# A change to a kernel

A Trainium2 kernel in raw Bass. Each change is traced through the code before it is run; then its result is given, and at the end why.

## The inputs

From the reference program:

~~~python
kernel_name = 'mk_prb_d1_jaxref_r4_7a048c'
~~~

The reference program's inputs, by name, type and shape:

~~~text
L0_attn_x: float32 [16, 512, 256]
L0_attn_w_down_q: float32 [128, 256]
L0_attn_w_down_kv: float32 [128, 256]
L0_attn_w_up_q: float32 [1024, 128]
L0_attn_w_up_k: float32 [1024, 128]
L0_attn_w_up_v: float32 [1024, 128]
L0_attn_w_out: float32 [256, 1024]
L0_attn_ln_scale: float32 [256]
L0_attn_ln_bias: float32 [256]
L0_ffn_centroids: float32 [8, 256]
L0_ffn_ln_g: float32 [256]
L0_ffn_ln_b: float32 [256]
L0_ffn_w1: float32 [8, 256, 1024]
L0_ffn_b1: float32 [8, 1024]
L0_ffn_w2: float32 [8, 1024, 256]
L0_ffn_b2: float32 [8, 256]
~~~

## The kernel

This version passes the check below. Parts that the changes do not touch are left out, as marked.

~~~python
from contextlib import ExitStack
import numpy as np
import concourse.bass as bass
from concourse import mybir
F32 = mybir.dt.float32
F32R = mybir.dt.float32r
I32 = mybir.dt.int32
ACT = mybir.ActivationFunctionType
ALU = mybir.AluOpType
AX = mybir.AxisListType
RADD = bass.bass_isa.ReduceOp.add
P = 128
S = 512
D = 256
KD = D // P
H = 16
DH = 64
L = 128
PAIRS = H // 2
TQ = S // P
E = 8
FF = 1024
NF = FF // P
EPS = 1e-5
SCALE = 1.0 / 8.0
BIG = -3.0e38
SHIFTS = [28, 25, 22, 19, 16, 13, 10, 7, 4, 1, 0]
CANDS = 7
MROWS = 2 * TQ
def layer_norm_stage(nc, t, a, B):
    sem = {}
    with ExitStack() as c:
        def sb(name, shape, dt=F32):
            return c.enter_context(nc.sbuf_tensor(name, shape, dt))
        for n in (*(f"{w}{k}" for w in ("x_loaded", "stored") for k in range(4)), "stats_ready", "aggr_ready", "rows_ready", "z_ready", "base_ready",
                  "zt_full", "norm_ready", "score_full", "score_copied", "tile_full", "tile_copied", "pool_step", "passed"):
            sem[n] = c.enter_context(nc.semaphore("ln_" + n))
        GB = min(4, B)
        x = sb("ln_x", [P, GB, TQ, D])
        st = sb("ln_stats", [P, GB, TQ, 6])
        mv = sb("ln_mv", [P, GB, TQ, 2])
        tmp = sb("ln_tmp", [P, 8, GB, TQ])
        rows = sb("ln_rows", [P, 3, GB, TQ])
        zb = sb("ln_zb", [P, GB, TQ, 2 * D])
        normT = sb("ln_normT", [P, 2, KD, S])
        scoreT = sb("ln_scoreT", [E, 2, S])
        ps_z = c.enter_context(nc.psum_tensor("ln_ps_z", [P, 2, KD, S], F32))
        ps_s = c.enter_context(nc.psum_tensor("ln_ps_s", [E, 2, S], F32))
        ps_t = c.enter_context(nc.psum_tensor("ln_ps_t", [P, 2, S], F32))
        raw = {n: sb("raw_" + n, s) for n, s in
               (("wq", [P, 2, H * DH]), ("wk", [P, 2, H * DH]), ("wv", [P, H * DH]), ("wd", [P, KD, 2, L]))}
        loads = [
            (raw["wq"][:], a["wq"]), (raw["wk"][:], a["wk"]), (raw["wv"][:], a["wv"]),
            (raw["wd"][:, :, 0], a["wdqT"].rearrange("(k p) l -> p k l", p=P)),
            (raw["wd"][:, :, 1], a["wdkvT"].rearrange("(k p) l -> p k l", p=P)),
            (t["wo"][:], a["woT"].rearrange("(h p) d -> p h d", p=P)),
            (t["cos"][:], a["cos"]), (t["sin"][:], a["sin"]), (t["own"][:], a["own_tile"]),
            (t["gb"][:, 0], a["attn_g"]), (t["gb"][:, 1], a["attn_b"]),
        ]
        weights_loaded, weights_rounded, weights_split = [
            c.enter_context(nc.semaphore("weights_" + n)) for n in ("loaded", "rounded", "split")]
        block = c.enter_context(nc.Block())
        ROWS0, SLOT0 = GB, 2
        @block.sync
        def _(sp):
            with sp.Fori(0, B // GB) as i:
                for k in range(GB):
                    sp.wait_ge(sem["base_ready"], GB * i + k + 1)
                    sp.wait_ge(sem["z_ready"], GB * i + k + 1)
                    sp.dma_start(x[:, k], t["x"][GB * i + k].rearrange("(t p) d -> p t d", p=P)).then_inc(sem[f"x_loaded{k}"], 16)
                for k in range(GB):
                    sp.wait_ge(sem["z_ready"], GB * i + k + 1 + ROWS0)
                    sp.wait_ge(sem["base_ready"], GB * i + k + 1 + ROWS0)
                    sp.dma_start(t["rows_by_seq"][GB * i + k], zb[:, k]).then_inc(sem[f"stored{k}"], 16)
            for k in range(GB):
                sp.wait_ge(sem[f"stored{k}"], 16 * (B // GB) + 16)
        @block.vector
        def _(dve):
            with dve.Fori(0, B // GB) as i:
                for k in range(GB):
                    dve.wait_ge(sem[f"x_loaded{k}"], 16 * i + 16)
                    for q in range(TQ):
                        last = nc.vector.bn_stats(st[:, k, q], x[:, k, q])
                last.then_inc(sem["stats_ready"], 1)
                dve.wait_ge(sem["stats_ready"], i + 1)
                dve.sem_inc(sem["passed"], 1)
                for k in range(GB):
                    for q in range(TQ):
                        last = nc.vector.bn_aggr(mv[:, k, q], st[:, k, q])
                last.then_inc(sem["aggr_ready"], 1)
                dve.wait_ge(sem["rows_ready"], i + 1)
                for k in range(GB):
                    dve.wait_ge(sem[f"stored{k}"], 16 * i + 16)
                    for q in range(TQ):
                        last = nc.vector.tensor_scalar(zb[:, k, q, 0:D], x[:, k, q], mv[:, k, q, 0:1],
                                                       rows[:, 0, k, q:q + 1], ALU.subtract, ALU.mult)
                    last.then_inc(sem["z_ready"], 1)
                for k in range(GB + 1):
                    if k < GB:
                        dve.wait_ge(sem["score_full"], GB * i + k + 1 + SLOT0)
                        nc.vector.tensor_copy(scoreT[:, k % 2], ps_s[:, k % 2]).then_inc(sem["score_copied"], 1)
                    if k:
                        j = k - 1
                        dve.wait_ge(sem["tile_full"], GB * i + j + 1)
                        nc.vector.tensor_copy(
                            t["scores"][:, :, bass.ds((GB * i + j) * TQ, TQ)],
                            ps_t[:, j % 2, 0:TQ * E].rearrange("p (t e) -> p e t", e=E)).then_inc(sem["tile_copied"], 1)
            dve.wait_ge(weights_loaded, 16 * len(loads))
            names = ("wq", "wk", "wv", "wd")
            for name in names:
                nc.vector.tensor_copy(t[name][:, 0], raw[name][:]).then_inc(weights_rounded, 1)
            for n, name in enumerate(names):
                dve.wait_ge(weights_rounded, n + 1)
                nc.vector.tensor_tensor(t[name][:, 1], raw[name][:], t[name][:, 0].bitcast(F32), ALU.subtract).then_inc(weights_split, 1)
        @block.gpsimd
        def _(pool):
            nc.gpsimd.memset(tmp[:, 7], -0.5).then_inc(sem["pool_step"], 1)
            pool.sem_inc(sem["base_ready"], ROWS0)
            pool.sem_inc(sem["z_ready"], ROWS0)
            for k in range(GB):
                pool.sem_inc(sem[f"stored{k}"], 16)
            with pool.Fori(0, B // GB) as i:
                pool.wait_ge(sem["aggr_ready"], i + 1)
                mean = mv[:, :, :, 0]
                var = mv[:, :, :, 1]
                steps = [
                    lambda: nc.gpsimd.tensor_scalar(tmp[:, 0], var, EPS, None, ALU.add),
                    lambda: nc.gpsimd.tensor_tensor(tmp[:, 1], tmp[:, 0], tmp[:, 7], ALU.pow),
                    lambda: nc.gpsimd.tensor_tensor(tmp[:, 2], var, tmp[:, 1], ALU.mult),
                    lambda: nc.gpsimd.tensor_tensor(tmp[:, 3], tmp[:, 2], tmp[:, 1], ALU.mult),
                    lambda: nc.gpsimd.tensor_scalar(tmp[:, 4], tmp[:, 3], EPS, None, ALU.add),
                    lambda: nc.gpsimd.tensor_tensor(tmp[:, 5], tmp[:, 4], tmp[:, 7], ALU.pow),
                    lambda: nc.gpsimd.tensor_tensor(rows[:, 0], tmp[:, 5], tmp[:, 1], ALU.mult),
                    lambda: nc.gpsimd.tensor_scalar(rows[:, 1], tmp[:, 1], 2.0, 1.0, ALU.mult, ALU.add),
                    lambda: nc.gpsimd.tensor_tensor(tmp[:, 6], mean, tmp[:, 1], ALU.mult),
                ]
                for j, step in enumerate(steps):
                    pool.wait_ge(sem["pool_step"], 9 * i + j + 1)
                    pool.sem_inc(sem["passed"], 1)
                    step().then_inc(sem["pool_step"], 1)
                pool.wait_ge(sem["pool_step"], 9 * i + 10)
                pool.sem_inc(sem["passed"], 1)
                nc.gpsimd.tensor_scalar(rows[:, 2], tmp[:, 6], -2.0, None, ALU.mult).then_inc(sem["rows_ready"], 1)
        @block.scalar
        def _(act):
            for dst, src in loads:
                act.dma_start(dst, src).then_inc(weights_loaded, 16)
            with act.Fori(0, B // GB) as i:
                act.wait_ge(sem["rows_ready"], i + 1)
                for j in range(GB + 1):
                    if j < GB:
                        act.wait_ge(sem[f"stored{j}"], 16 * i + 16)
                        for q in range(TQ):
                            last = nc.scalar.activation(zb[:, j, q, D:2 * D], x[:, j, q], ACT.Identity,
                                                        bias=rows[:, 2, j, q:q + 1], scale=rows[:, 1, j, q:q + 1])
                        last.then_inc(sem["base_ready"], 1)
                    if j:
                        k = j - 1
                        act.wait_ge(sem["zt_full"], GB * i + k + 1)
                        act.wait_ge(sem["score_full"], GB * i + k + 1)
                        for kd in range(KD):
                            last = nc.scalar.activation(normT[:, k % 2, kd], ps_z[:, k % 2, kd], ACT.Identity,
                                                        bias=t["ffn_b"][:, kd:kd + 1], scale=t["ffn_g"][:, kd:kd + 1])
                        last.then_inc(sem["norm_ready"], 1)
        @block.tensor
        def _(pe):
            for name in ("norm_ready", "score_copied", "tile_copied", "score_full"):
                pe.sem_inc(sem[name], SLOT0)
            with pe.Fori(0, B // GB) as i:
                for j in range(GB + 2):
                    if j < GB:
                        n = GB * i + j
                        pe.wait_ge(sem["z_ready"], n + 1 + ROWS0)
                        pe.wait_ge(sem["norm_ready"], n + 1)
                        for kd in range(KD):
                            for q in range(TQ):
                                last = nc.tensor.transpose(ps_z[:, j % 2, kd, q * P:(q + 1) * P],
                                                           zb[:, j, q, kd * P:(kd + 1) * P], t["ident"][:])
                        last.then_inc(sem["zt_full"], 1)
                    if 0 <= j - 1 < GB:
                        k = j - 1
                        n = GB * i + k
                        pe.wait_ge(sem["norm_ready"], n + 1 + SLOT0)
                        pe.wait_ge(sem["score_copied"], n + 1)
                        for kd in range(KD):
                            last = nc.tensor.matmul(ps_s[:, k % 2], t["centT"][:, kd], normT[:, k % 2, kd],
                                                    start=(kd == 0), stop=(kd == KD - 1))
                        last.then_inc(sem["score_full"], 1)
                    if 0 <= j - 2 < GB:
                        k = j - 2
                        n = GB * i + k
                        pe.wait_ge(sem["score_copied"], n + 1 + SLOT0)
                        pe.wait_ge(sem["tile_copied"], n + 1)
                        pe.sem_inc(sem["passed"], 1)
                        for q in range(TQ):
                            last = nc.tensor.transpose(ps_t[:, k % 2, q * E:(q + 1) * E],
                                                       scoreT[:, k % 2, q * P:(q + 1) * P], t["ident"][0:E, 0:E])
                        last.then_inc(sem["tile_full"], 1)
def attention_stage(nc, t, a, B):
    R = F32R
    NT = B * S // P
    C = B * S // E
    assert B == 2 * E
    with ExitStack() as c:
        def sb(name, shape, dt=F32):
            return c.enter_context(nc.sbuf_tensor("at_" + name, shape, dt))
        def sem(name):
            return c.enter_context(nc.semaphore("at_" + name))
        wq, wk, wv, wd, wo, cos, sin, own, gb = [t[n] for n in ("wq", "wk", "wv", "wd", "wo", "cos", "sin", "own", "gb")]
        zr = sb("zr", [P, TQ, D])
        h32 = sb("h32", [P, 2, S])
        hs = sb("hs", [P, 2, KD, S], R)
        cl = sb("cl", [P, 2, 2, S], R)
        V = sb("V", [P, TQ, H * DH])
        rot = sb("rot", [P, 4, S])
        qr = sb("qr", [P, S])
        kr = sb("kr", [P, S])
        kA = sb("kA", [P, 2, 2, S], R)
        kB = sb("kB", [P, 2, 2, S], R)
        qC = sb("qC", [P, 2, 2, S], R)
        qD = sb("qD", [P, 2, 2, S], R)
        mx = sb("mx", [P, MROWS])
        probs = sb("probs", [P, 2, TQ, 2, S])
        psum_k = sb("psum_k", [P, 2, S])
        den_t = sb("den_t", [P, S])
        rec_col = sb("rec_col", [P, S // 32])
        rec = sb("rec", [P, S])
        oT = sb("oT", [P, PAIRS, S])
        v = sb("rt_v", [P, NT])
        avail = sb("rt_avail", [P, NT])
        pen = sb("rt_pen", [P, NT])
        w = sb("rt_work", [P, 10, NT])
        ge = sb("rt_ge", [P, CANDS, NT])
        cand = sb("rt_cand", [P, CANDS], I32)
        cur = sb("rt_cur", [P, 2], I32)
        step = sb("rt_step", [P, 1], I32)
        cnt = sb("rt_cnt", [P, CANDS])
        tot = sb("rt_tot", [P, CANDS])
        flags = sb("rt_flags", [P, CANDS])
        one = sb("rt_one", [P, 8])
        nrem = sb("rt_nrem", [P, 2])
        pos = sb("rt_pos", [P, NT])
        posi = sb("rt_posi", [P, NT], I32)
        ring = [c.enter_context(nc.psum_tensor(f"at_ring{i}", [P, 2, S], F32)) for i in range(2)]
        mb = c.enter_context(nc.psum_tensor("at_maxima", [P, 2, S], F32))
        po = c.enter_context(nc.psum_tensor("at_out", [P, S], F32))
        xb = c.enter_context(nc.psum_tensor("at_mixed", [P, S], F32))
        ring_full, ring_read = sem("ring_full"), sem("ring_read")
        x_full, x_read = sem("x_full"), sem("x_read")
        m_full, m_read = sem("m_full"), sem("m_read")
        mt_full, m_rows = sem("mt_full"), sem("m_rows")
        pv_full, o_done = sem("pv_full"), sem("o_done")
        out_full, out_done = sem("out_full"), sem("out_done")
        qr_ready, kr_ready = sem("qr_ready"), sem("kr_ready")
        hi_ready, kb_ready = sem("hi_ready"), sem("kb_ready")
        alo_ready, qlo_ready = sem("alo_ready"), sem("qlo_ready")
        summed = sem("summed")
        rec_step = sem("rec_step")
        h32_ready, hhi_ready, hlo_ready = sem("h32_ready"), sem("hhi_ready"), sem("hlo_ready")
        c32_ready, chi_ready, clo_ready = sem("c32_ready"), sem("chi_ready"), sem("clo_ready")
        z_loaded, res_loaded, res_stored, reload = sem("z_loaded"), sem("res_loaded"), sem("res_stored"), sem("reload")
        rt_step, rt_asked, rt_count, rt_total, rt_list, rt_rows, rt_scattered = [
            sem("rt_" + n) for n in ("step", "asked", "count", "total", "list", "rows", "scattered")]
        start = sem("start")
        PV0, SUM0, O0, OUT0, STORED0 = 2, 6, 1, 1, 16
        PER_SEQ = TQ + PAIRS * TQ + 2
        def ring_local(b, kind, p=0, kt=0):
            last = isinstance(b, int) and b == B - 1
            if kind == "V":
                return kt
            if kind == "z":
                return TQ + 5 * TQ
            if kind == "c":
                return TQ + 6 * TQ + 1
            return TQ + TQ * p + kt + (0 if last else (p >= 5) + (p >= 6))
        def ring_at(b, kind, p=0, kt=0):
            return 2 + PER_SEQ * b + ring_local(b, kind, p, kt)
        def x_order(kind):
            order = []
            for p in range(PAIRS):
                order += [("den", p - 1)] if p else []
                order += [(w, p + 2) for w in ("qA", "qB", "kA", "kB")] if p + 2 < PAIRS or kind != "odd_last" else []
                order += [("list", j) for j in range(2) if LIST_AT.get((kind, j)) == p]
            return order + [("den", PAIRS - 1)]
        LIST_AT = {("odd", 0): 4, ("odd", 1): 5, ("even_last", 1): 0}
        KINDS = ("even", "odd", "even_last", "odd_last")
        X = {kind: {u: n for n, u in enumerate(x_order(kind))} for kind in KINDS}
        X_EVEN, X_ODD, X_EVEN_LAST = [len(X[kind]) for kind in KINDS[:3]]
        def x_uses(i, odd, last):
            before = 8 + (X_EVEN + X_ODD) * i + ((X_EVEN_LAST if last else X_EVEN) if odd else 0)
            return before, ("odd" if odd else "even") + ("_last" if last else "")
        def x_at(xs, use):
            return xs[0] + X[xs[1]][use]
        ROUNDS = len(SHIFTS)
        SUMS = ROUNDS + 2
        assert SUMS - 1 == PAIRS + LIST_AT["odd", 0]
        def each_pair(engine, body):
            with engine.Fori(0, E - 1) as i:
                body(i, 0, False)
                body(i, 1, False)
            body(E - 1, 0, True)
            body(E - 1, 1, True)
        WHAT = {"qA": (wq, 0, 0), "qB": (wq, 1, 0), "kA": (wk, 0, 1), "kB": (wk, 1, 1)}
        block = c.enter_context(nc.Block())
        @block.sync
        def _(sp):
            def load_z(b):
                sp.dma_start(zr[:], t["rows_by_seq"][b][:, :, 0:D]).then_inc(z_loaded, 16)
            def body(i, odd, last_two):
                b, last = 2 * i + odd, last_two and odd == 1
                if not last:
                    sp.wait_ge(res_stored, 16 * b + STORED0)
                    sp.sem_inc(reload, 1)
                    load_z(b + 1)
                    sp.wait_ge(ring_full, ring_at(b, "z") + 1)
                else:
                    sp.wait_ge(res_stored, 16 * b + STORED0)
                sp.sem_inc(reload, 1)
                sp.dma_start(zr[:], t["rows_by_seq"][b][:, :, D:2 * D]).then_inc(res_loaded, 16)
                sp.wait_ge(out_done, b + 1 + OUT0)
                sp.dma_start(t["rows_by_seq"][b][:, :, D:2 * D], zr[:]).then_inc(res_stored, 16)
            load_z(0)
            sp.wait_ge(ring_full, 1)
            sp.sem_inc(res_stored, STORED0)
            each_pair(sp, body)
            sp.wait_ge(res_stored, 16 * B + STORED0)
        @block.tensor
        def _(pe):
            T = nc.tensor
            def mm3(dst, w, x, first, last):
                T.matmul(dst, w[0], x[0], start=first, stop=False)
                T.matmul(dst, w[0], x[1], start=False, stop=False)
                return T.matmul(dst, w[1], x[0], start=False, stop=last)
            def ring_slot(n, local):
                if not (isinstance(n, int) and n < 2):
                    pe.wait_ge(ring_read, n - 1)
                return ring[local % 2]
            def transpose_z(b, n):
                pe.wait_ge(z_loaded, 16 * b + 16)
                slot = ring_slot(n, 0)
                for kd in range(KD):
                    for q in range(TQ):
                        last = T.transpose(slot[:, kd, q * P:(q + 1) * P], zr[:, q, kd * P:(kd + 1) * P], t["ident"][:])
                last.then_inc(ring_full, 1)
            def latents(b, n):
                pe.wait_ge(hlo_ready, b + 1)
                pe.wait_ge(hhi_ready, b + 1)
                slot = ring_slot(n, 1)
                for w in range(2):
                    for kd in range(KD):
                        last = mm3(slot[:, w], [wd[:, i, kd, w] for i in range(2)], [hs[:, i, kd] for i in range(2)],
                                   kd == 0, kd == KD - 1)
                last.then_inc(ring_full, 1)
            def values(b):
                for kt in range(TQ):
                    slot = ring_slot(ring_at(b, "V", 0, kt), kt)
                    for n in range(2):
                        last = mm3(slot[:, n], [cl[:, i, 1, kt * P:(kt + 1) * P] for i in range(2)],
                                   [wv[:, i, n * S:(n + 1) * S] for i in range(2)], True, True)
                    last.then_inc(ring_full, 1)
            def project(n, what, p, seq):
                if n is not None:
                    pe.wait_ge(x_read, n)
                if p % PAIRS == 0 and what == "qA":
                    pe.wait_ge(clo_ready, seq + 1)
                    pe.wait_ge(chi_ready, seq + 1)
                w, swap, which = WHAT[what]
                cols = slice((p % PAIRS) * P, (p % PAIRS + 1) * P)
                mm3(xb[:], [w[:, i, swap, cols] for i in range(2)], [cl[:, i, which] for i in range(2)],
                    True, True).then_inc(x_full, 1)
            def maxima(g, p, j, b=None):
                par, head = p % 2, j // 2
                if not (isinstance(g, int) and g == 0 and j == 0):
# ... lines 374 to 380 left out
                for i in range(2):
                    q = 2 * (j % 2) + i
                    last = T.matmul(mb[:, i], qC[:, par, head, q * P:(q + 1) * P], kA[:, par, head], start=True, stop=True)
                last.then_inc(m_full, 1)
            def maxima_rows(g):
                pe.wait_ge(m_read, 4 * g + 4)
                T.transpose(mb[0:MROWS, 0, 0:P], mx[:], t["ident"][:]).then_inc(mt_full, 1)
            def scores(b, g, p, kt):
# ... lines 389 to 396 left out
                for head in range(2):
                    T.matmul(slot[:, head], kA[:, par, head, keys], qC[:, par, head], start=True, stop=False)
                    last = T.matmul(slot[:, head], kB[0:DH + MROWS, par, head, keys], qD[0:DH + MROWS, par, head],
                                    start=False, stop=True)
                last.then_inc(ring_full, 1)
            def times_v(b, g, p, kt):
# ... lines 403 to 411 left out
            def denominators(xs, g, p):
                pe.wait_ge(x_read, x_at(xs, ("den", p)))
                pe.wait_ge(summed, 3 * g + 3 + SUM0)
                for head in range(2):
                    last = T.matmul(xb[head * DH:(head + 1) * DH], t["ones"][:, 0:DH], psum_k[:, head], start=True, stop=True)
                last.then_inc(x_full, 1)
            def earlier(xs, e, j):
                pe.wait_ge(x_read, x_at(xs, ("list", j)))
                pe.wait_ge(rt_list, 2 * e + (1 if xs[1] == "even_last" else j + 1))
                T.matmul(xb[:, 0:NT], t["before"][:], w[:, 8 + j], start=True, stop=True)
                T.matmul(xb[:, NT:2 * NT], t["ones"][:], w[:, 8 + j], start=True, stop=True).then_inc(x_full, 1)
            def out_pair(b, p):
                pe.wait_ge(o_done, PAIRS * b + p + 1 + O0)
                for q in range(TQ):
                    last = T.matmul(mb[:, q // 2, (q % 2) * D:(q % 2 + 1) * D], oT[:, p, q * P:(q + 1) * P], wo[:, p],
                                    start=(p == 0 and q % 2 == 0), stop=(p == PAIRS - 1), skip_group_check=True)
                if p == PAIRS - 1:
                    last.then_inc(out_full, 1)
            def body(i, odd, last_two):
                b, last = 2 * i + odd, last_two and odd == 1
                xs = x_uses(i, odd, last_two)
                values(b)
                for p in range(PAIRS):
                    g = PAIRS * b + p
                    prev = (b, g - 1, p - 1)
                    ahead = not last or p + 2 < PAIRS
                    nxt = not last or p + 1 < PAIRS
                    def proj(what):
                        if ahead:
                            project(x_at(xs, (what, p + 2)), what, p + 2, b + (p + 2) // PAIRS)
                    def mxs(j):
                        if nxt:
                            maxima(g + 1, p + 1, j, b)
                    if p:
                        times_v(*prev, 0)
                        times_v(*prev, 1)
                    scores(b, g, p, 0)
                    scores(b, g, p, 1)
                    if p:
                        denominators(xs, g - 1, p - 1)
                    mxs(0)
                    proj("qA")
                    if p:
                        times_v(*prev, 2)
                    mxs(1)
                    proj("qB")
                    scores(b, g, p, 2)
                    mxs(2)
                    proj("kA")
                    if p:
                        times_v(*prev, 3)
                    mxs(3)
                    scores(b, g, p, 3)
                    proj("kB")
                    if nxt:
                        maxima_rows(g + 1)
                    if p == 4 and not last:
                        transpose_z(b + 1, ring_at(b, "z"))
                    if p == 5 and not last:
                        latents(b + 1, ring_at(b, "c"))
                    for j in range(2):
                        if LIST_AT.get((xs[1], j)) == p:
                            earlier(xs, i, j)
                g = PAIRS * b + PAIRS - 1
                pe.wait_ge(m_rows, g + 1 if last else g + 2)
                for p in range(PAIRS - 2):
                    out_pair(b, p)
                for kt in range(TQ):
                    times_v(b, g, PAIRS - 1, kt)
                denominators(xs, g, PAIRS - 1)
                for p in (PAIRS - 2, PAIRS - 1):
                    out_pair(b, p)
# ... lines 484 to 491 left out
            maxima_rows(0)
            each_pair(pe, body)
        @block.scalar
        def _(act):
            A = nc.scalar
# ... lines 497 to 530 left out
            def rounded_k(p):
                par = p % 2
                for head in range(2):
                    last = A.copy(kB[0:DH, par, head], kr[head * DH:(head + 1) * DH])
                last.then_inc(kb_ready, 1)
            def exps(b, g, p, kt):
# ... lines 537 to 541 left out
                A.activation(probs[:, p % 2, kt], ring[ring_local(b, "S", p, kt) % 2][:], ACT.Exp, scale=SCALE).then_inc(ring_read, 1)
            def body(i, odd, last_two):
                b, last = 2 * i + odd, last_two and odd == 1
                xs = x_uses(i, odd, last_two)
                for kt in range(TQ):
                    n = ring_at(b, "V", 0, kt)
                    act.wait_ge(ring_full, n + 1)
                    if kt == 0:
                        act.wait_ge(pv_full, PAIRS * b + PV0)
                    A.copy(V[:, kt].rearrange("p (n s) -> p n s", n=2), ring[kt % 2][:]).then_inc(ring_read, 1)
                for p in range(PAIRS):
                    g = PAIRS * b + p
                    nxt = not last or p + 1 < PAIRS
                    done = ring_at(b, "V") if p == 0 else ring_at(b, "S", p - 1, TQ - 1) + 1
                    if nxt:
                        rounded(g + 1, p + 1, 0, done)
                    exps(b, g, p, 0)
                    if nxt:
                        rounded(g + 1, p + 1, 1, None)
                    exps(b, g, p, 1)
                    if nxt:
                        rounded_k(p + 1)
                    exps(b, g, p, 2)
                    exps(b, g, p, 3)
                    if p == 4 and not last:
                        normed(b + 1, ring_at(b, "z"))
                    if p == 5 and not last:
                        latent(b + 1, ring_at(b, "c"), x_at(xs, ("kB", PAIRS - 1)) + 1)
# ... lines 570 to 574 left out
            rounded_k(0)
            each_pair(act, body)
        @block.vector
        def _(dve):
            V_ = nc.vector
            steps, first_step = [0], [0]
            neg, K, thr = one[:, 0:1], one[:, 1:2], cur[:, 0:1]
            def link(ins):
                ins.then_inc(rt_step, 1)
                steps[0] += 1
                dve.wait_ge(rt_step, first_step[0] + steps[0])
            def route_sign(e):
                s = t["scores"][:, bass.ds(e, 1), :].rearrange("p o t -> p (o t)")
                link(V_.tensor_tensor(v[:], s, avail[:], ALU.mult))
                link(V_.tensor_tensor(v[:], v[:], pen[:], ALU.add))
                link(V_.tensor_scalar(w[:, 0], v[:], 0.0, None, ALU.is_ge, ALU.add, accum_out=cnt[:, 0:1]))
                dve.sem_inc(rt_count, 1)
# ... lines 592 to 643 left out
            def route_place(xs):
                prefix(xs, 1)
                link(V_.tensor_scalar(w[:, 5], w[:, 5], nrem[:, 1:2], None, ALU.add))
                link(V_.tensor_tensor(w[:, 5], w[:, 5], w[:, 9], ALU.mult))
                link(V_.tensor_tensor(pos[:], pos[:], w[:, 5], ALU.add))
            def route_remove():
                link(V_.tensor_tensor(avail[:], avail[:], w[:, 9], ALU.subtract))
                link(V_.tensor_scalar(pen[:], avail[:], -BIG, BIG, ALU.mult, ALU.add))
                link(V_.tensor_scalar(nrem[:, 0:1], nrem[:, 0:1], -float(C), None, ALU.add))
                link(V_.tensor_scalar(nrem[:, 1:2], nrem[:, 1:2], float(C), None, ALU.add))
            STEPS = 3 + 9 + 6 * ROUNDS + 8 + 1 + 3 + 3 + 3 + 3 + 4
# ... lines 655 to 682 left out
            def k_rest(g, p, head):
                par, s = p % 2, slice(head * DH, (head + 1) * DH)
                o = slice((1 - head) * DH, (2 - head) * DH)
                dve.wait_ge(hi_ready, 2 * g + head + 1)
                V_.tensor_tensor(kA[o, par, head], kr[s], kA[s, par, head].bitcast(F32), ALU.subtract).then_inc(alo_ready, 1)
            def q_rest(g, p):
                V_.tensor_tensor(qD[0:DH, p % 2, 1], qr[DH:P], qC[DH:P, p % 2, 1].bitcast(F32), ALU.subtract).then_inc(qlo_ready, 1)
            def reduce(g, j):
                dve.wait_ge(m_full, 4 * g + j + 1)
                V_.tensor_reduce(mx[:, 2 * j:2 * j + 2], mb[:], AX.X, ALU.max, negate=True).then_inc(m_read, 1)
            def rotate(n, what, g):
                dve.wait_ge(x_full, n + 1)
# ... lines 695 to 697 left out
                V_.tensor_tensor(rot[:, (0 if q else 2) + (what[1] == "B")], xb[:], (sin if what[1] == "B" else cos)[:],
                                 ALU.mult).then_inc(x_read, 1)
# ... lines 700 to 705 left out
            def den_rows(xs, g, p):
                dve.wait_ge(x_full, x_at(xs, ("den", p)) + 1)
                V_.transpose(den_t[:], xb[:]).then_inc(x_read, 1)
            def reciprocals(xs, g, p):
                dve.wait_ge(x_read, x_at(xs, ("den", p)) + 1)
                V_.reciprocal(rec_col[:], den_t[:, ::32]).then_inc(rec_step, 1)
                dve.wait_ge(rec_step, 2 * g + 1)
                V_.transpose(rec[:], rec_col[:].unsqueeze(2).broadcast_to([P, S // 32, 32])).then_inc(rec_step, 1)
            def normalise(b, last, g, p):
# ... lines 715 to 718 left out
                V_.tensor_tensor(oT[:, p], po[:], rec[:], ALU.mult).then_inc(o_done, 1)
            def body(i, odd, last_two):
                b, last = 2 * i + odd, last_two and odd == 1
                xs = x_uses(i, odd, last_two)
                for p in range(PAIRS):
                    g = PAIRS * b + p
                    ahead = not last or p + 2 < PAIRS
                    nxt = not last or p + 1 < PAIRS
                    def turn(what):
                        if ahead:
                            rotate(x_at(xs, (what, p + 2)), what, g + 2)
                    def red(j):
                        if nxt:
                            reduce(g + 1, j)
                    route_first(i, xs, last_two, PAIRS * odd + p)
                    if nxt:
                        k_rest(g + 1, p + 1, 0)
                    if p:
                        den_rows(xs, g - 1, p - 1)
                    red(0)
                    if nxt:
                        k_rest(g + 1, p + 1, 1)
                    turn("qA")
                    if p:
                        reciprocals(xs, g - 1, p - 1)
                    red(1)
                    turn("qB")
                    if nxt:
                        q_rest(g + 1, p + 1)
                    red(2)
                    turn("kA")
                    red(3)
                    if p:
                        normalise(b, last, g - 1, p - 1)
                    turn("kB")
                    if nxt:
                        row_maxima(g + 1, p + 1)
                    route_second(i, xs, last_two, PAIRS * odd + p)
                g = PAIRS * b + PAIRS - 1
                den_rows(xs, g, PAIRS - 1)
                reciprocals(xs, g, PAIRS - 1)
                normalise(b, last, g, PAIRS - 1)
                dve.wait_ge(out_full, b + 1 + OUT0)
                dve.wait_ge(res_loaded, 16 * b + 16)
                V_.tensor_tensor(zr[:].rearrange("p (i q) d -> p i (q d)", i=2), zr[:].rearrange("p (i q) d -> p i (q d)", i=2),
                                 mb[:], ALU.add).then_inc(out_done, 1)
# ... lines 765 to 788 left out
            row_maxima(0, 0)
            each_pair(dve, body)
        @block.gpsimd
        def _(pool):
            G = nc.gpsimd
            def rest(dst, src, hi, ready, n, done):
                pool.wait_ge(ready, n)
                G.tensor_tensor(dst, src, hi.bitcast(F32), ALU.subtract).then_inc(done, 1)
            def q_rest(g, p):
                pool.wait_ge(hi_ready, 2 * g + 1)
                G.tensor_tensor(qD[0:DH, p % 2, 0], qr[0:DH], qC[0:DH, p % 2, 0].bitcast(F32), ALU.subtract).then_inc(qlo_ready, 1)
# ... lines 800 to 811 left out
            def sum_partitions(e, j):
                width = CANDS if 1 <= j <= ROUNDS else 1
                pool.wait_ge(rt_count, SUMS * e + j + 1)
                pool.sem_inc(rt_asked, 1)
                G.partition_all_reduce(tot[:, 0:width], cnt[:, 0:width], P, RADD).then_inc(rt_total, 1)
# ... lines 817 to 822 left out
            def add(b, g, p, kt, free=None):
# ... lines 824 to 830 left out
                G.tensor_tensor(psum_k[:], src, probs[:, p % 2, kt], ALU.add).then_inc(summed, 1)
            def body(i, odd, last_two):
                b, last = 2 * i + odd, last_two and odd == 1
                xs = x_uses(i, odd, last_two)
                for p in range(PAIRS):
                    g = PAIRS * b + p
                    ahead = not last or p + 2 < PAIRS
                    nxt = not last or p + 1 < PAIRS
                    free = xs[0] if p == 0 else x_at(xs, ("den", p - 1)) + 1
                    if nxt:
                        q_rest(g + 1, p + 1)
                    if not last_two and PAIRS * odd + p < SUMS:
                        sum_partitions(i, PAIRS * odd + p)
                    add(b, g, p, 1, free)
                    if ahead:
                        sum_q(x_at(xs, ("qB", p + 2)), g + 2)
                    add(b, g, p, 2)
                    if ahead:
                        sum_k(x_at(xs, ("kB", p + 2)), g + 2)
                    add(b, g, p, 3)
                    if p == 4 and not last:
                        rest(hs[:, 1], h32[:], hs[:, 0], hhi_ready, b + 2, hlo_ready)
                    if p == 5 and not last:
                        rest(cl[:, 1], h32[:], cl[:, 0], chi_ready, b + 2, clo_ready)
                    if last_two:
                        k = PAIRS * odd + p
                        scatter_order(range(NT * (k - 1) // (2 * PAIRS - 1), NT * k // (2 * PAIRS - 1)) if k else ())
# ... lines 858 to 860 left out
            for p in range(2):
                sum_q(4 * p + 1, p)
                sum_k(4 * p + 3, p)
                if p == 0:
                    q_rest(0, 0)
            each_pair(pool, body)
            pool.wait_ge(rt_scattered, 16 * NT)
def ffn_stage(nc, t, a, B):
    R = F32R
    C = B * S // E
    UT = min(S, C)
    TU = UT // P
    UNITS = C // UT
    CT = C // P
    NB = 2 * UNITS
    AHEAD = NB // 2
    out_rows = t["out"].rearrange("b s d -> (b s) d")
    with ExitStack() as c:
        def sb(name, shape, dt=F32):
            return c.enter_context(nc.sbuf_tensor("ff_" + name, shape, dt))
        def sem(name):
            return c.enter_context(nc.semaphore("ff_" + name))
# ... lines 883 to 895 left out
        ps_z = c.enter_context(nc.psum_tensor("ff_ps_z", [P, KD, S], F32))
        ps_h = c.enter_context(nc.psum_tensor("ff_ps_h", [P, 4, S], F32))
        ps_o = c.enter_context(nc.psum_tensor("ff_ps_o", [P, 2, S], F32))
# ... lines 899 to 908 left out
        def acc(q):
            return ps_o[:, q // 2, (q % 2) * D:(q % 2 + 1) * D]
        block = c.enter_context(nc.Block())
        def each(engine_loop, body):
            if E // 2 > 1:
                with engine_loop(0, E // 2 - 1) as i:
                    body(i, False)
            body(E // 2 - 1, True)
        @block.sync
        def _(sp):
            def load(e, k, expert):
                load_small(k, expert)
                sp.dma_start(raw1[:], a["w1"][expert].rearrange("(k p) f -> p k f", p=P)).then_inc(w_loaded, 16)
                sp.dma_start(raw2[:], a["w2"][expert].rearrange("(n p) d -> p n d", p=P)).then_inc(w_loaded, 16)
            def load_small(k, expert):
                src = t["order"].rearrange("(e t p) o -> e p (t o)", p=P, e=E)[expert]
                sp.dma_start(idx[k][:], src, allow_slow_non_contiguous=True).then_inc(small[k], 16)
                sp.dma_start(b1[k][:], a["b1"][expert]).then_inc(small[k], 16)
                sp.dma_start(b2[k][:], a["b2"][expert].unsqueeze(0).broadcast_to([P, D])).then_inc(small[k], 16)
            def body(i, last):
                for k in range(2):
                    if last and k == 1:
                        break
                    e = 2 * i + k
                    sp.wait_ge(w_split, 2 * (e + 1))
                    sp.sem_inc(reload, 1)
                    for u in range(UNITS * (1 - k), UNITS * (2 - k)):
                        sp.wait_ge(scattered[u], 16 * TU * (i + k) + SC0)
                        sp.sem_inc(reload, 1)
                    load(e, 1 - k, e + 1)
            load(0, 0, 0)
            sp.sem_inc(added, A0)
            sp.sem_inc(gelu_done, G0)
            sp.sem_inc(down_done, H0)
            each(sp.Fori, body)
        @block.gpsimd
        def _(pool):
            G = nc.gpsimd
            def gather(i, u):
                i, u = i + u // NB, u % NB
                k, first = u // UNITS, (u % UNITS) * TU
                pool.wait_ge(scattered[u], 16 * TU * i + SC0)
                if u % UNITS == 0:
                    pool.wait_ge(small[k], 48 * (i + 1))
                pool.sem_inc(gather_begun, 1)
                for q in range(TU):
                    G.indirect_dma_start(rows[u][:, q], None, t["rows"],
                                         bass.IndirectOffsetOnAxis(ap=idx[k][:, first + q:first + q + 1], axis=0)
                                         ).then_inc(gathered[u], 16)
            def scatter(i, u):
                k, first = u // UNITS, (u % UNITS) * TU
                pool.wait_ge(added, NB * i + u + 1 + A0)
                pool.sem_inc(scatter_begun, 1)
                for q in range(TU):
                    G.indirect_dma_start(out_rows, bass.IndirectOffsetOnAxis(ap=idx[k][:, first + q:first + q + 1], axis=0),
                                         rows[u][:, q, D:2 * D], None).then_inc(scattered[u], 16)
            def bias(i, u):
                k = u // UNITS
                pool.wait_ge(gathered[u], 16 * TU * (i + 1))
                pool.wait_ge(small[k], 48 * (i + 1))
                G.tensor_tensor(rows[u][:, :, D:2 * D], rows[u][:, :, D:2 * D],
                                b2[k][:].unsqueeze(1).broadcast_to([P, TU, D]), ALU.add).then_inc(biased, 1)
            def rest(i, u):
                n = NB * i + u
                pool.wait_ge(n_hi, n + 1)
                par = u % 2
                G.tensor_tensor(nT[par][:, 1], n32[:], nT[par][:, 0].bitcast(F32), ALU.subtract).then_inc(n_lo, 1)
            def body(i, last):
                for u in range(NB):
                    end = last and u == NB - 1
                    if not (last and u + AHEAD >= NB):
                        gather(i, u + AHEAD)
                    bias(i, u)
                    if not end:
                        rest(i, u + 1)
                    scatter(i, u)
            for u in range(NB):
                pool.dma_start(primer[:, u:u + 1], t["order"][0:P]).then_inc(scattered[u], 16)
            for u in range(AHEAD):
                gather(0, u)
            rest(0, 0)
            each(pool.Fori, body)
            for u in range(NB):
                pool.wait_ge(scattered[u], 16 * TU * (E // 2) + SC0)
        @block.tensor
        def _(pe):
            T = nc.tensor
            def transposed(i, u):
                n = NB * i + u
                i, u = i + u // NB, u % NB
                pe.wait_ge(gathered[u], 16 * TU * (i + 1))
                if not (isinstance(n, int) and n == 0):
                    pe.wait_ge(z_read, n)
                for kd in range(KD):
                    for q in range(TU):
                        last = T.transpose(ps_z[:, kd, q * P:(q + 1) * P], rows[u][:, q, kd * P:(kd + 1) * P], t["ident"][:])
                last.then_inc(z_full, 1)
            def up(i, u, f):
                k, par = u // UNITS, u % 2
                n = NF * (NB * i + u) + f
                if f == 0:
                    pe.wait_ge(n_lo, NB * i + u + 1)
                    pe.wait_ge(w_split, 2 * (2 * i + k) + 2)
                pe.wait_ge(gelu_done, n - 3 + G0)
                dst = ps_h[:, f % 4, 0:UT]
                for kd in range(KD):
                    wt = [w1[k][:, j, kd, f * P:(f + 1) * P] for j in range(2)]
                    x = [nT[par][:, j, kd] for j in range(2)]
                    T.matmul(dst, wt[0], x[0], start=(kd == 0), stop=False)
                    T.matmul(dst, wt[0], x[1], start=False, stop=False)
                    last = T.matmul(dst, wt[1], x[0], start=False, stop=(kd == KD - 1))
                last.then_inc(up_full, 1)
            def down(i, u, f):
                k = u // UNITS
                n = NF * (NB * i + u) + f
                pe.wait_ge(h_lo, n + 1 + L0)
                if f == 0:
                    pe.wait_ge(added, NB * i + u + A0)
                for q in range(TU):
                    x = [hh[:, f % 4, j, q * P:(q + 1) * P] for j in range(2)]
                    wt = [w2[k][:, j, f] for j in range(2)]
                    for m, (xx, ww) in enumerate(((x[0], wt[0]), (x[0], wt[1]), (x[1], wt[0]))):
                        last = T.matmul(acc(q), xx, ww, start=(f == 0 and m == 0 and q % 2 == 0),
                                        stop=(f == NF - 1 and m == 2), skip_group_check=True)
                last.then_inc(down_done, 1)
            def body(i, last):
                for u in range(NB):
                    for f in range(NF):
                        up(i, u, f)
                        if f >= 2:
                            down(i, u, f - 2)
                        if f == 4 and not (last and u == NB - 1):
                            transposed(i, u + 1)
                    down(i, u, NF - 2)
                    down(i, u, NF - 1)
            transposed(0, 0)
            each(pe.Fori, body)
        @block.scalar
        def _(act):
            A = nc.scalar
            def normed(i, u):
                n = NB * i + u
                par = u % 2
                act.wait_ge(z_full, n + 1)
                if not (isinstance(n, int) and n == 0):
                    act.wait_ge(n_lo, n)
                for kd in range(KD):
                    last = A.activation(n32[:, kd], ps_z[:, kd, 0:UT], ACT.Identity, bias=t["ffn_b"][:, kd:kd + 1],
                                        scale=t["ffn_g"][:, kd:kd + 1])
                    last.then_inc(z_read if kd else n32_half, 1)
                act.wait_ge(n32_half, n + 1)
                act.wait_ge(z_read, n + 1)
                A.copy(nT[par][:, 0], n32[:]).then_inc(n_hi, 1)
            def body(i, last):
                for u in range(NB):
                    k = u // UNITS
                    for f in range(NF):
                        n = NF * (NB * i + u) + f
                        act.wait_ge(up_full, n + 1)
                        if f == 0 and u % UNITS == 0:
                            act.wait_ge(small[k], 48 * (i + 1))
                        act.wait_ge(h_lo, n - 1 + L0)
                        A.activation(h32[:, f % 2], ps_h[:, f % 4, 0:UT], ACT.Gelu_apprx_tanh,
                                     bias=b1[k][:, f:f + 1]).then_inc(gelu_done, 1)
                        if f == 4 and not (last and u == NB - 1):
                            normed(i, u + 1)
            normed(0, 0)
            each(act.Fori, body)
        @block.vector
        def _(dve):
            V = nc.vector
            def convert(e, k, part):
                dst, src = ((w1, raw1), (w2, raw2))[part // 2]
                if part == 0:
                    dve.wait_ge(w_loaded, 32 * (e + 1))
                if part % 2 == 0:
                    V.tensor_copy(dst[k][:, 0], src[:]).then_inc(w_rounded, 1)
                else:
                    dve.wait_ge(w_rounded, 2 * e + part // 2 + 1)
                    V.tensor_tensor(dst[k][:, 1], src[:], dst[k][:, 0].bitcast(F32), ALU.subtract).then_inc(w_split, 1)
            def body(i, last):
                for u in range(NB):
                    k = u // UNITS
                    for f in range(NF):
                        n = NF * (NB * i + u) + f
                        dve.wait_ge(gelu_done, n + 1 + G0)
                        dve.wait_ge(down_done, n - 3 + H0)
                        V.tensor_copy(hh[:, f % 4, 0], h32[:, f % 2]).then_inc(h_hi, 1)
                        dve.wait_ge(h_hi, n + 1)
                        V.tensor_tensor(hh[:, f % 4, 1], h32[:, f % 2], hh[:, f % 4, 0].bitcast(F32),
                                        ALU.subtract).then_inc(h_lo, 1)
                        if u % UNITS == UNITS - 1 and 3 <= f <= 6 and not (last and k == 1):
                            dve.wait_ge(added, NB * i + u + A0)
                            convert(2 * i + k + 1, 1 - k, f - 3)
                    dve.wait_ge(down_done, NF * (NB * i + u + 1) + H0)
                    dve.wait_ge(biased, NB * i + u + 1)
                    if TU == 4:
                        o = rows[u][:, :, D:2 * D]
                        last_add = V.tensor_tensor(o, ps_o[:].rearrange("p i (q d) -> p (i q) d", q=2), o, ALU.add)
                    else:
                        for q in range(TU):
                            o = rows[u][:, q, D:2 * D]
                            last_add = V.tensor_tensor(o, acc(q), o, ALU.add)
                    last_add.then_inc(added, 1)
            dve.sem_inc(h_lo, L0)
            for part in range(4):
                convert(0, 0, part)
            each(dve.Fori, body)
def build(nc, B, a, out, stages=4):
    T = B * S
    NT = T // P
    rows = nc.dram_tensor("rows_scratch", (T, 2 * D), F32).ap()
    order = nc.dram_tensor("order_scratch", (T, 1), I32).ap()
    with ExitStack() as c:
        def sb(name, shape, dt=F32):
            return c.enter_context(nc.sbuf_tensor(name, shape, dt))
# ... lines 1125 to 1143 left out
        ):
            t[name] = attention_stack.enter_context(nc.sbuf_tensor("at_" + name, shape, dt))
        scores_stack = c.enter_context(ExitStack())
        def sc(name, shape, dt=F32):
            return scores_stack.enter_context(nc.sbuf_tensor(name, shape, dt))
# ... lines 1149 to 1153 left out
        loaded = c.enter_context(nc.semaphore("consts_loaded"))
        with nc.Block() as block:
            @block.sync
            def _(sp):
                loads = [
                    (t["ident"][:], a["ident"]),
                    (t["before"][:], a["before"]),
                    (t["ones"][:], a["ones"]),
                    (t["ffn_g"][:], a["ffn_g"]),
                    (t["ffn_b"][:], a["ffn_b"]),
                    (t["centT"][:], a["centT"].rearrange("(k p) e -> p k e", p=P)),
                    (t["token_ids"][:], a["token_ids"]),
                    (t["cand_bits"][:], a["cand_bits"]),
                ]
                for dst, src in loads:
                    sp.dma_start(dst, src).then_inc(loaded, 16)
                sp.wait_ge(loaded, 16 * len(loads))
# ... lines 1171 to 1177 left out
def constants(B):
    NT = B * S // P
# ... lines 1180 to 1198 left out
def arrays_of(inputs):
    i = {k: np.asarray(v) for k, v in inputs.items()}
    cc = np.ascontiguousarray
    B = i["L0_attn_x"].shape[0]
    def columns(v):
        return cc(v.reshape(-1, P).T)
# ... lines 1205 to 1216 left out
def kernel(**inputs):
    import concourse.bacc as bacc
    from concourse.bass_utils import run_bass_kernel_spmd
    arrays = arrays_of(inputs)
    B = arrays["x"].shape[0]
    nc = bacc.Bacc("TRN2", target_bir_lowering=False, num_devices=1)
    a = {n: nc.dram_tensor("in_" + n, v.shape, mybir.dt.from_np(v.dtype), kind="ExternalInput").ap() for n, v in arrays.items()}
    out = nc.dram_tensor("out", (B, S, D), F32, kind="ExternalOutput").ap()
# ... lines 1225 to 1228 left out
~~~

## The check

Each version is built for the chip and then run in the instruction-level simulator with its race detector on. The run must end, and the outputs must be finite and agree with the reference within bounds. A version can fail by a data race, a semaphore race, a deadlock, NaN or inf, wrong values, a read of memory that it has not written, or a refusal by the build. The simulator fills memory that was never written with NaN and refuses most reads of bytes that still belong to an earlier tile.

## Change 1, to the kernel above

~~~diff
--- before.py
+++ after.py
@@ -60,23 +60,33 @@
         weights_loaded, weights_rounded, weights_split = [
             c.enter_context(nc.semaphore("weights_" + n)) for n in ("loaded", "rounded", "split")]
         block = c.enter_context(nc.Block())
-        ROWS0, SLOT0 = GB, 2
+        SLOT0 = 2
+        def each(engine, body):
+            if B // GB > 1:
+                with engine.Fori(0, B // GB - 1) as i:
+                    body(i, False)
+            body(B // GB - 1, True)
         @block.sync
         def _(sp):
-            with sp.Fori(0, B // GB) as i:
+            def load(i, k):
+                sp.dma_start(x[:, k], t["x"][GB * i + k].rearrange("(t p) d -> p t d", p=P)).then_inc(sem[f"x_loaded{k}"], 16)
+            def body(i, last):
                 for k in range(GB):
+                    sp.wait_ge(sem["z_ready"], GB * i + k + 1)
+                    sp.sem_inc(sem["passed"], 1)
                     sp.wait_ge(sem["base_ready"], GB * i + k + 1)
-                    sp.wait_ge(sem["z_ready"], GB * i + k + 1)
-                    sp.dma_start(x[:, k], t["x"][GB * i + k].rearrange("(t p) d -> p t d", p=P)).then_inc(sem[f"x_loaded{k}"], 16)
-                for k in range(GB):
-                    sp.wait_ge(sem["z_ready"], GB * i + k + 1 + ROWS0)
-                    sp.wait_ge(sem["base_ready"], GB * i + k + 1 + ROWS0)
+                    sp.sem_inc(sem["passed"], 1)
+                    if not last:
+                        load(i + 1, k)
                     sp.dma_start(t["rows_by_seq"][GB * i + k], zb[:, k]).then_inc(sem[f"stored{k}"], 16)
+            for k in range(GB):
+                load(0, k)
+            each(sp, body)
             for k in range(GB):
                 sp.wait_ge(sem[f"stored{k}"], 16 * (B // GB) + 16)
         @block.vector
         def _(dve):
-            with dve.Fori(0, B // GB) as i:
+            def stats(i):
                 for k in range(GB):
                     dve.wait_ge(sem[f"x_loaded{k}"], 16 * i + 16)
                     for q in range(TQ):
@@ -88,6 +98,7 @@
                     for q in range(TQ):
                         last = nc.vector.bn_aggr(mv[:, k, q], st[:, k, q])
                 last.then_inc(sem["aggr_ready"], 1)
+            def body(i, last_group):
                 dve.wait_ge(sem["rows_ready"], i + 1)
                 for k in range(GB):
                     dve.wait_ge(sem[f"stored{k}"], 16 * i + 16)
@@ -95,6 +106,8 @@
                         last = nc.vector.tensor_scalar(zb[:, k, q, 0:D], x[:, k, q], mv[:, k, q, 0:1],
                                                        rows[:, 0, k, q:q + 1], ALU.subtract, ALU.mult)
                     last.then_inc(sem["z_ready"], 1)
+                if not last_group:
+                    stats(i + 1)
                 for k in range(GB + 1):
                     if k < GB:
                         dve.wait_ge(sem["score_full"], GB * i + k + 1 + SLOT0)
@@ -105,6 +118,8 @@
                         nc.vector.tensor_copy(
                             t["scores"][:, :, bass.ds((GB * i + j) * TQ, TQ)],
                             ps_t[:, j % 2, 0:TQ * E].rearrange("p (t e) -> p e t", e=E)).then_inc(sem["tile_copied"], 1)
+            stats(0)
+            each(dve, body)
             dve.wait_ge(weights_loaded, 16 * len(loads))
             names = ("wq", "wk", "wv", "wd")
             for name in names:
@@ -115,8 +130,6 @@
         @block.gpsimd
         def _(pool):
             nc.gpsimd.memset(tmp[:, 7], -0.5).then_inc(sem["pool_step"], 1)
-            pool.sem_inc(sem["base_ready"], ROWS0)
-            pool.sem_inc(sem["z_ready"], ROWS0)
             for k in range(GB):
                 pool.sem_inc(sem[f"stored{k}"], 16)
             with pool.Fori(0, B // GB) as i:
@@ -170,7 +183,7 @@
                 for j in range(GB + 2):
                     if j < GB:
                         n = GB * i + j
-                        pe.wait_ge(sem["z_ready"], n + 1 + ROWS0)
+                        pe.wait_ge(sem["z_ready"], n + 1)
                         pe.wait_ge(sem["norm_ready"], n + 1)
                         for kd in range(KD):
                             for q in range(TQ):
~~~

### Trace

1. Hunks in order.
 - Hunk 1: `ROWS0` is removed and `SLOT0 = 2` kept. A helper `each` runs a loop over all groups but the last, then calls the last group with plain integers.
 - Hunk 1, sync: the first loads are issued up front. The load of group i+1 into `x[:, k]` now follows the waits on `z_ready` and `base_ready` of group i, just before the store of `zb[:, k]`. `passed` gains increments.
 - Hunks 2 to 5, vector: `stats` is split out. `stats(0)` runs first, and `stats(i + 1)` runs between the z rows and the score copies of group i. It touches `st`, `mv`, `stats_ready` and `aggr_ready`.
 - Hunk 6, gpsimd: the presets of `base_ready` and `z_ready` go; the preset of `stored` stays.
 - Hunk 7, tensor: the wait on `z_ready` loses `ROWS0`.

2. Sizes. `assert B == 2 * E` gives B = 16, GB = 4 and four groups. `each` loops i = 0..2, then calls body(3, True). Pool, ACT and PE keep `Fori(0, 4)`. The largest load index is GB*(2+1)+3 = 15, inside the batch. No buffer grows.

3. Do all users of the presets agree? `z_ready` is waited on by sync and PE, `base_ready` by sync alone. Sync for i=0, k=0 now waits for 1 and 1; before, its store waited for 1+4 against a preset of 4. PE at n=0 waits `z_ready >= 1`; at n=15 it waits for 16, and DVE gives 4*4 = 16. No printed line of this stage still names `ROWS0`. Each of these two semaphores now has a single incrementer, so no foreign increment can meet their waits.

4. Can the load of group 1 overwrite `x[:, 0]` while it is read? The readers are `bn_stats`, the DVE `tensor_scalar` and the ACT Identity. Sync waits `z_ready >= 1`, carried by the last `tensor_scalar` of k=0, and `base_ready >= 1`, carried by the last activation of j=0. The `bn_stats` reads lie before `dve.wait_ge(sem["stats_ready"], i + 1)`, so they are complete. The Trainium skill's PSUM page calls the ScalarE and VectorE queues strict FIFO and says that an engine-attached update fires on completion, which covers the earlier q. At i=2, k=3 the waits are 12 and 12 before the load of sequence 15. The overwrite is ordered.

5. Is the count on `x_loaded{k}` sound? Load 0 gives 16, load 1 gives 32. Load 1 is issued only after `z_ready` of group 0, which follows DVE's wait for 16. Two loads on one k are never in flight together, which is the hazard the Trainium skill's DMA page warns of for a shared semaphore. DVE waits 16*(i+1)+16: 32, 48, 64 for the later groups, and four loads give 64.

6. Does `stats(i + 1)` destroy statistics still wanted? For i=0, `bn_stats` of group 1 overwrites `st`, whose last reader was `bn_aggr` of group 0. That carried `aggr_ready`, on which Pool waited before it raised `rows_ready`, and DVE waited `rows_ready >= 1` in body(0). Then `bn_aggr` of group 1 overwrites `mv`. Pool's reads of `mv` ended before that same `rows_ready`. DVE's own `tensor_scalar` reads ended before `z_ready`; sync waited on it, loaded, and DVE waited on `x_loaded`. The chain runs through all four k. Nothing is lost.

7. May Pool now rewrite `rows` while ACT is still using it? Pool of group 1 starts on `aggr_ready >= 2`, earlier than it used to. ACT reads `rows[:, 1]` and `rows[:, 2]` in the base activations of group 0. `aggr_ready` = 2 needs every `x_loaded{k}` at 32, each of which needs `base_ready >= k + 1`, up to 4. So all four base bursts of group 0 are complete. `rows[:, 0]` is read by DVE before `z_ready` reaches 4, also waited on by sync. For `tmp[:, 6]`, the final step of group 0 increments `rows_ready`, on which DVE waited before `stats(1)`. This closes too.

8. Does moving the statistics ahead of the score copies make a cycle? DVE in `stats(i + 1)` needs `base_ready` = 4i+4, that is, ACT's base3.
 - ACT order: base0, base1, norm0, base2, norm1, base3, norm2, norm3. So base3 needs norm0 and norm1.
 - norm1 needs `zt_full` 4i+2 and `score_full` 4i+2. With the preset of 2 the latter is 4i matmuls, all of earlier groups.
 - PE issues zt0, zt1, then score0. zt1 at n=4i+1 waits `norm_ready >= 4i+2`, that is 4i norms, all earlier; `z_ready` is complete since DVE passed the z rows.
 - PE must have left group i-1. Its last tile waits `score_copied >= 4i+2`, that is 4i copies, all done by DVE before body(i), and `tile_copied` 4i, which needs only 4i-2 copies.
 
 No score copy of group i is needed before base3. For i=0 the values are 2, 2, 2 against presets of 2. Sync waits on nothing else inside its loop, and body(3, True) skips the statistics. The cycle does not form.

9. Can `zb` be overwritten too early? DVE writes group i+1 after the score copies of group i, the last of which waits `score_full >= 4i+6`. That is the fourth score matmul, behind all transposes of `zb` on PE, whose matmuls the Trainium skill's TensorE page says complete in program order. Both halves also wait on `stored{k}`: for group 1, 32 = preset 16 + the first store. ACT may begin group i+1 sooner, but its columns D:2D are read only by the store, and PE reads columns 0:256.

10. Does ACT read the new `x` before it lands? Its wait `rows_ready >= i + 2` follows `aggr_ready`, which follows DVE's wait on all four `x_loaded`. The PE transposes of group i+1 wait on its `z_ready`.

11. The end of the stage: sync waits `stored{k}` >= 16*4+16 = 80, and the preset of 16 with four stores gives 80. Nobody waits on `passed`, so sync's increments on it cannot meet a wait. Scores and tiles keep their lines and indices, with an integer 3 for the last group; `bass.ds(12*4+..., 4)` stays inside 64 columns. `last` is a local in `stats` and in the vector body, and the flag is `last_group`, so no name clashes. Engines and operands of each instruction are unchanged.

12. Weighing. No fault was met. The riskiest new access is Pool's early rewrite of `rows` for group i+1 beside ACT's reads; it is closed by `sp.wait_ge(sem["base_ready"], GB * i + k + 1)` ahead of the load that `stats(i + 1)` awaits. The next is the possible cycle at base3, closed by ACT's order. Lines of `build` are partly left out, but the change does not rest on them. The forecast is a pass.

Verdict before the run: it passes the check (chance of passing: 90 in 100).

### Result

The version passed the check.

## Why change 1 passed

A near version deadlocked:

~~~text
DeadlockException: Deadlock detected!
simulate(): machine quiescent with 5 timeline(s) still parked — deadlock:
  The program has branches, so an instruction said to be still to come may never run.
  Core 0: PL is stuck at I-11492 (FusedRegOps, just before kernel.py:140): ln_aggr_ready (Sem110) is 1 and must be >= 2. Everything found on this core that adds to it has run; DVE I-226 (BNStatsAggregate, kernel.py:99) is the last in program order.
  Core 0: DVE is stuck at I-11485 (FusedRegOps, just before kernel.py:106): ln_rows_ready (Sem111) is 1 and must be >= 2. PL I-431 (TensorScalarPtr, kernel.py:156) adds 1 on each pass of its loop, and PL is stuck in that loop at I-11492.
[cut]
~~~

From that version to this one:

~~~diff
--- before.py
+++ after.py
@@ -99,5 +99,5 @@
                         last = nc.vector.bn_aggr(mv[:, k, q], st[:, k, q])
                 last.then_inc(sem["aggr_ready"], 1)
-            def body(i, last):
+            def body(i, last_group):
                 dve.wait_ge(sem["rows_ready"], i + 1)
                 for k in range(GB):
@@ -107,5 +107,5 @@
                                                        rows[:, 0, k, q:q + 1], ALU.subtract, ALU.mult)
                     last.then_inc(sem["z_ready"], 1)
-                if not last:
+                if not last_group:
                     stats(i + 1)
                 for k in range(GB + 1):
~~~

The moved statistics keep running because the group flag and the instruction variable have different names: `def body(i, last_group):` and `if not last_group:`. That is where the change could most easily have broken.

In the near version the parameter was `last`. Inside that body, `last = nc.vector.tensor_scalar(...)` rebinds it to an instruction before `if not last:`. The instruction object counts as true, so `stats(i + 1)` is never emitted; only `stats(0)` remains, as the count of 1 in the message shows.

The message fits. `ln_aggr_ready` is 1 and must be >= 2, and everything that adds to it has run. PL therefore never reaches its second `rows_ready` increment, and DVE, in its second group, waits for `ln_rows_ready` >= 2. The deciding rule is Python's local rebinding, seen in the code; the message gives the missing increment.

With the flag renamed, `stats(1)` to `stats(3)` follow `stats(0)`, giving four increments of `aggr_ready` for Pool's four trips. The overlap itself is ordered: sync waits on `z_ready` and `base_ready` of group i before it reloads `x[:, k]`, and `stats(i + 1)` waits on those loads. The simulator pass agrees with this order but settles nothing about the chip.

The trace in hindsight. The deciding step is 11, where "the flag is `last_group`, so no name clashes" closes the exact fault of the near version, though in one clause. Steps 4 to 8 close the ordering and cycle risks, and their counts hold on recount: waits of 12 and 12 before sequence 15, `score_copied` 4i+2. So does `stored` 80 in step 11.

Step 1 is false in "Hunks 2 to 5, vector": the diff has six hunks, vector being 2 to 4, gpsimd 5, tensor 6; the split of `stats` starts in hunk 1. Step 12 ranked the `rows` rewrite riskiest, while the near run broke on the flag.

The pass settles, for the simulator, the doubts over the cycle at base3 and the `rows` rewrite. No step rests on left-out lines.

To carry over. When a loop body becomes a Python function with a last-trip flag, check that no assignment inside it, such as `last = nc.vector...`, rebinds the flag before it is tested, and count the emitted increments against the waiting loop's trips.
